# A change to a kernel

A Trainium2 kernel in raw Bass. Each change is traced through the code before it is run; then its result is given, and at the end why.

## The inputs

From the reference program:

~~~python
kernel_name = 'mk_recurrent_d1_jaxref_r8_b316b1'
~~~

The reference program's inputs, by name, type and shape:

~~~text
L0_attn_u: float32 [4, 256, 256]
L0_attn_W_in: float32 [1156, 256]
L0_attn_W_conv: float32 [640, 1, 4]
L0_attn_b_conv: float32 [640]
L0_attn_dt_bias: float32 [4]
L0_attn_A_log: float32 [4]
L0_attn_D: float32 [4]
L0_attn_norm_w: float32 [512]
L0_attn_W_out: float32 [256, 512]
L0_ffn_wg: float32 [256, 8]
L0_ffn_fc1_w: float32 [8, 256, 1024]
L0_ffn_fc1_b: float32 [8, 1024]
L0_ffn_fc2_w: float32 [8, 1024, 256]
L0_ffn_fc2_b: float32 [8, 256]
~~~

## The kernel

This version passes the check below. Parts that the changes do not touch are left out, as marked.

~~~python
from contextlib import ExitStack
import concourse.bass as bass
from concourse import mybir
F32 = mybir.dt.float32
BF16 = mybir.dt.bfloat16
I32 = mybir.dt.int32
U32 = mybir.dt.uint32
F16 = mybir.dt.float16
ALU = mybir.AluOpType
ACT = mybir.ActivationFunctionType
AX_X = mybir.AxisListType.X
P = 128
TAPS = 4
EPS = 1e-5
XN_SCALE = 1024.0
GATE_SCALE = 4096.0
TINY = 2.0 ** -43
EXP1 = float(1 << 23)
DROPPED = float(1 << 20)
def layer(nc, x, w_in_t, w_small, head_params, channel_params, w_out_t,
          fc1_w, fc1_b, fc2_w, fc2_b, out):
    TOKENS, DM = x.shape
    KD = DM // P
    TILES = TOKENS // P
    HEADS = head_params.shape[1] // 3
    DI = w_out_t.shape[0]
    HT = DI // P
    STATE = (w_in_t.shape[1] - 2 * DI - HEADS) // 2
    EXPERTS, _, HIDDEN = fc1_w.shape
    FT = HIDDEN // P
    CHOICES = 2
    Q = CHOICES * TILES
    CAP = CHOICES * TOKENS // EXPERTS
    CH = CAP // P
    SPLIT = (5, 7)
    PARTS = 2
    SPAN = 512
    SPANS = TOKENS // SPAN
    SEQ = 256
    SEQS = TOKENS // SEQ
    NSMALL = HEADS + EXPERTS
    CTILES = HT + 1
    NX = CTILES * SPANS
    EARLY = CTILES
    NCONV = 7
    assert HT == HEADS and STATE == 64 and CH == 2 and KD == 2
    xn_dram = nc.dram_tensor("xn_rows", [TOKENS, PARTS * DM], F16).ap()
    moe_dram = nc.dram_tensor("moe_rows", [TOKENS, DM], F32).ap()
    decay_dram = nc.dram_tensor("decay_rows", [TILES * HEADS, P], F32).ap()
    with ExitStack() as ctx:
        def sb(name, shape, dt=F32):
            return ctx.enter_context(nc.sbuf_tensor(name, shape, dt))
        def sem(name):
            return ctx.enter_context(nc.semaphore(name))
        bank = [ctx.enter_context(nc.psum_tensor(f"bank{i}", [P, 512], F32)) for i in range(8)]
        x_sb = sb("x_sb", [P, TILES, DM])
        xh = sb("xh", [P, TILES, PARTS, DM], F16)
        xn_t = sb("xn_t", [P, KD, TOKENS])
        win = sb("win", [P, KD, w_in_t.shape[1]])
        wsmall = sb("wsmall", [P, KD, NSMALL])
        heads = sb("heads", [P, 3 * HEADS])
        chan = sb("chan", [P, CTILES * TAPS + CTILES + HT])
        taps = sb("taps", [P, CTILES * TAPS])
        wout = sb("wout", [P, HT, DM])
        zs = sb("zs", [P, HT, TOKENS])
        xc = sb("xc", [P, HT, TOKENS])
        bc = sb("bc", [P, TOKENS])
# ... lines 68 to 111 left out
        w1 = sb("w1", [P, 2, KD, HIDDEN])
# ... lines 113 to 119 left out
        w1s = sb("w1s", [P, 2, PARTS, KD, HIDDEN], F16)
# ... lines 121 to 132 left out
        exps = sb("exps", [P, EXPERTS + 1])
        to_half = sb("to_half", [P, EXPERTS + 1])
        fc1_back = sb("fc1_back", [P, EXPERTS + 1])
        eo = sb("eo", [P, 2, CH, DM])
        g_kept = sb("g_kept", [P, HT, SEQ])
        nothing = sb("nothing", [P, 2])
        zeros = eo[:, :, :, :].rearrange("p u h c -> p (u h c)")
        xn = hid[:, 0, :, :].rearrange("p f s -> p (f s)").rearrange("p (t c) -> p t c", c=DM)
        onehot = hid[:, 1, :, :].rearrange("p f s -> p (f s)").bitcast(F16).rearrange("p (q s) -> p q s", q=Q)
        x_tok = xn_t[:, :, :].rearrange("p k t -> p (k t)")[:, 0:2 * HT * P].rearrange(
            "p (c h l) -> p c h l", c=2, h=HT)
        was_conv = conv[:, :, :].rearrange("p j l -> p (j l)")
        def halves(a):
            return a.bitcast(F16).rearrange("p (a f c) -> p a f c", a=PARTS, f=FT)
        hids = halves(x_sb[:, :, :].rearrange("p t c -> p (t c)"))
        win16 = w2[:, 2, :, :].rearrange("p f c -> p (f c)").bitcast(F16)[:, 0:PARTS * KD * CTILES * P].rearrange(
            "p (a k c) -> p a k c", a=PARTS, k=KD)
        xn16_t = x_sb[:, :, :].rearrange("p t c -> p (t c)").bitcast(F16).rearrange(
            "p (a k t) -> p a k t", a=PARTS, k=KD)
        w2s = halves(win[:, :, :].rearrange("p k c -> p (k c)")[:, 0:PARTS * FT * DM // 2])
        s_out = was_conv[:, 4 * SPAN:5 * SPAN].rearrange("p (t c) -> p t c", c=DM)
        junk2 = was_conv[:, 5 * SPAN:7 * SPAN].bitcast(F16)
        was_xh = xh[:, :, :, :].rearrange("p t a c -> p (t a c)").bitcast(F32)
        g = was_xh[:, 0:HT * SEQ].rearrange("p (h l) -> p h l", h=HT)
        gsq = was_xh[:, HT * SEQ:2 * HT * SEQ].rearrange("p (h l) -> p h l", h=HT)
        g_last = w1s[:, 0, 0, :, :].rearrange("p k f -> p (k f)").bitcast(F32).rearrange("p (h l) -> p h l", h=HT)
        gs = [g, g_kept, g, g_last]
        def rows_of(a):
            return a.rearrange("p k f -> p (k f)").rearrange("p (t c) -> p t c", c=DM)
        moe, x_again, moe_s = rows_of(w1[:, 0, :, :]), rows_of(w1[:, 1, :, :]), w2[:, 0, :, :]
        x_loaded = [sem(f"x_loaded{i}") for i in range(2)]
        wsmall_loaded = sem("wsmall_loaded")
        heads_loaded = sem("heads_loaded")
        chan_loaded = sem("chan_loaded")
        b1_loaded = sem("b1_loaded")
        win_loaded = [sem(f"win_loaded{i}") for i in range(2)]
        wout_loaded = sem("wout_loaded")
        w1_loaded = [sem(f"w1_loaded{u}") for u in range(2)]
        w2_loaded = [sem(f"w2_loaded{u}") for u in range(3)]
        b2_loaded = [sem(f"b2_loaded{u}") for u in range(3)]
        zeros_ready = sem("zeros_ready")
        moe_cleared = sem("moe_cleared")
        blanks_ready = sem("blanks_ready")
        masks_ready = sem("masks_ready")
        taps_ready = sem("taps_ready")
        wout_scaled = sem("wout_scaled")
        dve_steps = sem("dve_steps")
        var_ready = sem("var_ready")
# ... lines 181 to 233 left out
        w1_split = sem("w1_split")
# ... lines 235 to 272 left out
        w1_v = fc1_w.rearrange("e (k p) f -> e p k f", p=P)
        w2_v = fc2_w.rearrange("e (f p) d -> e p f d", p=P)
        decay_v = decay_dram.rearrange("(b r) l -> b (r l)", b=SEQS)
        HALF = TILES // 2
        E = EXPERTS
        dt_bias = heads[:, 0:HEADS]
        a_log = heads[:, HEADS:2 * HEADS]
        def d_skip(h):
            return heads[:, 2 * HEADS + h:2 * HEADS + h + 1]
        def tap(c, j):
            return taps[:, c * TAPS + j:c * TAPS + j + 1]
        def conv_bias(c):
            return chan[:, CTILES * TAPS + c:CTILES * TAPS + c + 1]
        def norm_w(h):
            return chan[:, CTILES * TAPS + CTILES + h:CTILES * TAPS + CTILES + h + 1]
        Z = [(m, n) for n in range(SPANS) for m in range(HT)]
        X = [(m, n) for n in range(SPANS) for m in [HT] + list(range(HT))]
        Z_BANK = [5, 6, 7, 4, 0, 1, 4, 0]
        X_BANK = [5, 6, 7]
        PROJ = [("z", j) for j in range(HT * SPANS)] + [("x", j) for j in range(NX)]
        WARM_UP = 16
        TRANSPOSED, FC1_BANKS, CB_BANK, Y_BANKS = 0, [1, 2, 3, 4], 5, [6, 7]
        S_BANKS = [[TRANSPOSED, TRANSPOSED], [TRANSPOSED, TRANSPOSED], [3, 4], Y_BANKS]
        NB1 = len(FC1_BANKS)
        FIRST_SUMS = bank[3][:, TILES * NSMALL:TILES * NSMALL + 3]
        ROW_SUMS = bank[CB_BANK][:, SEQ + P:SEQ + P + TILES]
        B1_TOTALS = bank[3][:, TILES * NSMALL + 3:TILES * NSMALL + 4 + EXPERTS]
        TURNED = bank[3][0:TILES * HEADS, P:2 * P]
        TABLE = bank[2][:, P:P + CH * 4 * EXPERTS].rearrange("p (h j e) -> p h j e", h=CH, j=4)
        PRODUCTS = [(0, 0), (0, 1), (1, 0)]
        def turned_by_dma(e):
            return 16 * CH * (e // 2 if e % 2 == 0 else (e + 1) // 2)
        def out_rows(b, c):
            at = c * DM if S_BANKS[b][0] == S_BANKS[b][1] else 0
            return bank[S_BANKS[b][c]][:, at:at + DM]
        def proj_index(kind, j):
            return PROJ.index((kind, j)) + 1
        def splits_to(e):
            return SPLIT.index(e) + 1
        block = ctx.enter_context(nc.Block())
        @block.sync
        def _(sp):
            def load_w1(e):
                sp.dma_start(w1[:, e % 2, :, :], w1_v[e:e + 1].rearrange("e p k f -> (e p) k f")
                             ).then_inc(w1_loaded[e % 2], 16)
            def load_w2(e):
                sp.dma_start(w2[:, e % 3, :, :], w2_v[e:e + 1].rearrange("e p f d -> (e p) f d")
                             ).then_inc(w2_loaded[e % 3], 16)
                sp.dma_start(b2[:, e % 3, :], fc2_b[e:e + 1].to_broadcast([P, DM])).then_inc(b2_loaded[e % 3], 16)
            def turn_slots(e):
                sp.wait_ge(slots_loaded[e % 2], 32 * (e // 2 + 1))
                if e >= 2:
                    sp.wait_ge(fc1_psum, (e - 1) * FT)
                for h in range(CH):
                    sp.dma_start(slots_t[:, e % 2, :, :, h * P:(h + 1) * P].rearrange("p a k s -> p (a k) s"),
                                 slots[:, e % 2, h, :], transpose=True).then_inc(slots_turned[e % 2], 16)
            def load_decays(b):
                sp.dma_start(decays[:, :, :].rearrange("p h l -> p (h l)"),
                             decay_v[b:b + 1].to_broadcast([P, 2 * HEADS * P])).then_inc(decays_loaded, 16)
# ... lines 332 to 334 left out
            for n in range(2):
                c = slice(n * DI, DI if n == 0 else w_in_t.shape[1])
                sp.dma_start(win[:, :, c], win_v[:, :, c]).then_inc(win_loaded[n], 16)
            load_w1(0)
            load_w1(1)
            sp.wait_ge(zeros_ready, 1)
            for i in range(TOKENS // (4 * P)):
# ... lines 342 to 346 left out
            def turn_xn(i):
                for t in range(i * HALF, (i + 1) * HALF):
                    sp.dma_start(xn16_t[:, :, :, t * P:(t + 1) * P].rearrange("p a k s -> p (a k) s"),
                                 xh[:, t, :, :].rearrange("p a c -> p (a c)"), transpose=True
                                 ).then_inc(xn_turned[i], 16)
            for i in range(2):
                half = slice(i * HALF, (i + 1) * HALF)
                sp.wait_ge(xn_split, (i + 1) * HALF)
                sp.dma_start(xn_v[:, half, :], xh[:, half, :, :].rearrange("p t a c -> p t (a c)")
                             ).then_inc(xn_stored, 16)
            turn_xn(0)
            sp.dma_start(wout[:, :, :], w_out_t.rearrange("(h p) d -> p h d", p=P)).then_inc(wout_loaded, 16)
            sp.wait_ge(w1_split, 1)
            load_w1(2)
            sp.wait_ge(decay_t_ready, 1)
            sp.dma_start(decay_dram, decay_t[:, :]).then_inc(decay_stored, 16)
            turn_slots(1)
            turn_xn(1)
            sp.wait_ge(w1_split, 2)
            load_w1(3)
            sp.wait_ge(decay_stored, 16)
            load_decays(0)
            load_w2(1)
            for e in range(E):
                if e == 0:
                    turn_slots(2)
                    turn_slots(3)
                elif 2 <= e and e + 2 < E:
                    turn_slots(e + 2)
                if e + 4 < E:
                    sp.wait_ge(w1_split, e + 3)
                    load_w1(e + 4)
                if e == 0:
                    sp.wait_ge(proj_psum, len(PROJ))
# ... lines 381 to 384 left out
                if e == E - 3:
                    sp.wait_ge(w1_split, E)
                    sp.dma_start(x_again, x_v).then_inc(x_reloaded, 16)
                if e + 3 < E:
# ... lines 389 to 403 left out
        def _(pool):
            G = nc.gpsimd
# ... lines 406 to 422 left out
            G.iota(token_no[:, :], pattern=[[P, TILES]], base=1, channel_multiplier=1,
                   allow_small_or_imprecise_dtypes=True).then_inc(masks_ready, 1)
            G.memset(nothing[:, :], 0.0).then_inc(masks_ready, 1)
            G.memset(b1_sum[:, 0:1], 0.0).then_inc(b1_blank, 1)
            for t in range(TILES):
# ... lines 428 to 436 left out
            def gather(e):
                if e == 2:
                    pool.wait_ge(slots_t_psum, 1)
                elif e > 2:
                    pool.wait_ge(slots_turned[e % 2], turned_by_dma(e - 2))
                for h in range(CH):
                    G.indirect_dma_start(
                        out=slots[:, e % 2, h, :], out_offset=None, in_=xn_dram,
                        in_offset=bass.IndirectOffsetOnAxis(ap=gather_i[:, h, e:e + 1].bitcast(U32), axis=0),
                        bounds_check=TOKENS - 1, oob_is_err=False).then_inc(slots_loaded[e % 2], 16)
# ... lines 447 to 454 left out
            def scatter(e):
                u = e % 2
                for h in range(CH):
                    if e >= 1:
                        pool.wait_ge(rows_scattered[1 - u][h], 16 * ((e - 1) // 2 + 1))
                for h in range(CH):
                    pool.wait_ge(eo_ready, e * CH + h + 1)
                    G.indirect_dma_start(
                        out=moe_dram,
                        out_offset=bass.IndirectOffsetOnAxis(ap=row_i[:, h, e:e + 1].bitcast(U32), axis=0),
                        in_=eo[:, u, h, :], in_offset=None, bounds_check=TOKENS - 1,
                        oob_is_err=False, compute_op=ALU.add).then_inc(rows_scattered[u][h], 16)
# ... lines 467 to 476 left out
        def _(act):
            A = nc.scalar
# ... lines 479 to 482 left out
            def transposed(t):
                act.wait_ge(xn_t_psum, t + 1)
                A.copy(xn_t[:, :, t * P:(t + 1) * P],
                       bank[t % 2][:, 0:KD * P].rearrange("p (k c) -> p k c", k=KD)).then_inc(xn_t_ready, 1)
            for i in range(2):
                half = slice(i * HALF, (i + 1) * HALF)
                act.wait_ge(var_ready, i + 1)
                A.activation(std[:, half], stat[:, 9, half], ACT.Sqrt, scale=1.0 / XN_SCALE ** 2).then_inc(std_ready, 1)
                act.wait_ge(shift_ready, i + 1)
                for t in range(i * HALF + 1, (i + 1) * HALF, 2):
                    A.activation(xn[:, t, :], x_sb[:, t, :], ACT.Identity, bias=shift[:, t:t + 1],
                                 scale=rstd[:, t:t + 1]).then_inc(xn_ready[1], 1)
                for t in range(i * HALF, (i + 1) * HALF):
                    transposed(t)
            def square_w1(e):
                act.wait_ge(w1_loaded[e % 2], 16 * (e // 2 + 1))
                junk = w1s[:, e % 2, 0, :, :].rearrange("p k f -> p (k f)")
                A.activation(junk, w1[:, e % 2, :, :].rearrange("p k f -> p (k f)"), ACT.Square,
                             accum_out=squares[:, e + 1:e + 2]).then_inc(w1_squared, 1)
            def square_w2(e):
                act.wait_ge(w2_loaded[e % 3], 16 * (e // 3 + 1))
                A.activation(junk2, w2[:, e % 3, :, :].rearrange("p f c -> p (f c)"), ACT.Square,
                             accum_out=squares2[:, e:e + 1]).then_inc(w2_squared, 1)
            def high_w2(e):
                act.wait_ge(scales_ready, e + 1)
                if e > SPLIT[0]:
                    act.wait_ge(fc2_psum, CH * (e - 1))
                A.activation(w2s[:, 0, :, :].rearrange("p f c -> p (f c)"),
                             w2[:, e % 3, :, :].rearrange("p f c -> p (f c)"), ACT.Copy,
                             scale=to_half2[:, e:e + 1]).then_inc(w2_high, 1)
            def high_w1(e):
                act.wait_ge(scales_ready, max(e, 1))
                act.wait_ge(w1_squared, e + 1)
                A.activation(w1s[:, e % 2, 0, :, :].rearrange("p k f -> p (k f)"),
                             w1[:, e % 2, :, :].rearrange("p k f -> p (k f)"), ACT.Copy,
                             scale=to_half[:, e + 1:e + 2]).then_inc(w1_high, 1)
            act.wait_ge(heads_loaded, 16)
            A.activation(a_exp[:, :], a_log, ACT.Exp).then_inc(exp_out_ready, 1)
            act.wait_ge(exp_in_ready, 1)
            A.activation(ex[:, :, :], lg[:, :, :], ACT.Exp, scale=1.0 / XN_SCALE).then_inc(exp_out_ready, 1)
            act.wait_ge(exp_in_ready, 2)
            A.activation(dtw[:, 2, :, :], dtw[:, 1, :, :], ACT.Exp).then_inc(exp_out_ready, 1)
            act.wait_ge(win_loaded[1], 16)
            A.activation(win16[:, 0, :, :], win[:, :, DI:DI + CTILES * P], ACT.Square, accum_out=squares[:, 0:1]
                         ).then_inc(win_squared, 1)
            square_w1(0)
            def silu_z(j):
                m, n = Z[j]
                act.wait_ge(proj_psum, proj_index("z", j))
                A.activation(zs[:, m, n * SPAN:(n + 1) * SPAN], bank[Z_BANK[j]][:, :], ACT.Silu,
                             scale=1.0 / XN_SCALE).then_inc(z_ready, 1)
            def first_tap(j):
                m, _ = X[j]
                if j >= NCONV:
                    act.wait_ge(conv_read, j - NCONV + 1)
                act.wait_ge(taps_ready, 1)
                act.wait_ge(proj_psum, proj_index("x", j))
                A.activation(conv[:, j % NCONV, :], bank[X_BANK[j % 3]][:, :], ACT.Copy, scale=tap(m, TAPS - 1)
                             ).then_inc(tap_ready, 1)
            def conv_silu(j):
                m, n = X[j]
                act.wait_ge(conv_ready, j + 1)
                dst = bc[:, n * SPAN:(n + 1) * SPAN] if m == HT else xc[:, m, n * SPAN:(n + 1) * SPAN]
                A.activation(dst, conv[:, j % NCONV, :], ACT.Silu, bias=conv_bias(m)).then_inc(conv_read, 1)
                if m == HT:
                    act.wait_ge(conv_read, j + 1)
                    act.dma_start(c_low[:, n * SPAN:(n + 1) * SPAN], bc[STATE:2 * STATE, n * SPAN:(n + 1) * SPAN]
                                  ).then_inc(c_moved[n], 16)
# ... lines 551 to 561 left out
            for j in range(3):
                first_tap(j)
            def scale_wout():
                act.wait_ge(wout_loaded, 16)
                for h in range(HT):
                    A.activation(wout[:, h, :], wout[:, h, :], ACT.Copy, scale=norm_w(h)).then_inc(wout_scaled, 1)
            def gelus(e):
                act.wait_ge(scales_ready, max(e, 1))
                if e >= 2:
                    act.wait_ge(fc2_psum, CH * (e - 1))
                for f in range(FT):
                    act.wait_ge(fc1_psum, e * FT + f + 1)
                    A.activation(hid[:, e % 2, f, :], bank[FC1_BANKS[f % NB1]][:, 0:CAP], ACT.Gelu,
                                 bias=b1[:, e, f:f + 1], scale=fc1_back[:, e + 1:e + 2]).then_inc(hid_ready, 1)
            def copy_x(b):
                if b == 0:
                    act.wait_ge(proj_psum, len(PROJ))
                else:
                    act.wait_ge(y_psum, 2 * b)
                for c in range(2):
                    act.wait_ge(xt_psum, 2 * b + c + 1)
                    for h in range(HT):
                        A.activation(x_tok[:, c, h, :], bank[Y_BANKS[c]][:, h * P:(h + 1) * P], ACT.Copy,
                                     scale=dt_sb[:, 2 * b + c, h:h + 1]).then_inc(xt_ready, 1)
            def bias_rows(e):
                u = e % 2
                act.wait_ge(b2_loaded[e % 3], 16 * (e // 3 + 1))
                for h in range(CH):
                    if e >= 2:
                        act.wait_ge(rows_scattered[u][h], 16 * (e // 2))
                    A.activation(eo[:, u, h, :], b2[:, e % 3, :], ACT.Copy, scale=slot_gate[:, h, e:e + 1]
                                 ).then_inc(eo_biased, 1)
            def square_g(b):
                if b:
                    act.wait_ge(gsum_ready, b)
                for i in range(2):
                    act.wait_ge(g_ready, 2 * b + i + 1)
                    A.square(gsq[:, 2 * i:2 * i + 2, :], gs[b][:, 2 * i:2 * i + 2, :]).then_inc(gsq_ready, 1)
            def copy_s(b):
                act.wait_ge(s_psum, 2 * b + 2)
                for c in range(2):
                    A.copy(s_out[:, 2 * b + c, :], out_rows(b, c)).then_inc(s_ready, 1)
            def silu_moe(i):
                t = slice(2 * i, 2 * i + 2)
                act.wait_ge(moe_loaded[i], 16)
                A.activation(moe_s[:, t, :], moe[:, t, :], ACT.Silu).then_inc(moe_silu, 1)
# ... lines 608 to 611 left out
            for e in range(E):
# ... lines 613 to 617 left out
                    gelus(e + 1)
                if e == 2:
                    bias_rows(2)
                if e == 0:
                    act.wait_ge(moe_cleared, 16 * TOKENS // (4 * P))
                    act.wait_ge(gates_known, 1)
                    bias_rows(0)
                if e == 1:
                    square_w1(3)
                    scale_wout()
                if e + 2 < E:
                    high_w1(e + 2)
                if e + 1 in SPLIT:
                    high_w2(e + 1)
                if e == 0:
                    first_tap(5)
                    first_tap(6)
                    conv_silu(0)
                    conv_silu(1)
                    first_tap(7)
                    for j in range(2, 5):
                        conv_silu(j)
                    first_tap(8)
                    first_tap(9)
                    A.activation(nothing[:, 1:2], nothing[:, 0:1], ACT.Gelu)
                if e == 1:
                    bias_rows(1)
                if 1 <= e and e + 3 < E:
                    square_w1(e + 3)
                if e + 2 in SPLIT:
                    square_w2(e + 2)
                if e == 3:
                    bias_rows(3)
                if 3 <= e and e + 1 < E:
                    bias_rows(e + 1)
                if e == 2:
                    for j in range(5, NX):
                        conv_silu(j)
                    A.activation(nothing[:, 1:2], nothing[:, 0:1], ACT.Gelu)
                    square_g(0)
                if e in (3, 5):
                    square_g(e // 2)
            copy_x(SEQS - 1)
            A.activation(nothing[:, 1:2], nothing[:, 0:1], ACT.Silu)
            square_g(SEQS - 1)
            for i in range(4):
# ... lines 664 to 668 left out
        def _(dve):
            V = nc.vector
            chained = [0]
            def step(ins):
                chained[0] += 1
                ins.then_inc(dve_steps, 1)
            def link(ins):
                step(ins)
                dve.wait_ge(dve_steps, chained[0])
            def stats(i):
                dve.wait_ge(x_loaded[i], 16)
                for t in range(i * HALF, (i + 1) * HALF):
                    step(V.bn_stats(bn[:, t, :], x_sb[:, t, :]))
                dve.wait_ge(dve_steps, chained[0])
                for t in range(i * HALF, (i + 1) * HALF):
                    step(V.bn_aggr(mv[:, t, :], bn[:, t, :]))
                dve.wait_ge(dve_steps, chained[0])
                half = slice(i * HALF, (i + 1) * HALF)
                V.tensor_scalar(stat[:, 9, half], mv[:, half, 1], EPS, None, ALU.add).then_inc(var_ready, 1)
            def normalise(i):
                half = slice(i * HALF, (i + 1) * HALF)
                dve.wait_ge(std_ready, i + 1)
                link(V.reciprocal(rstd[:, half], std[:, half]))
                V.scalar_tensor_tensor(shift[:, half], mv[:, half, 0], -1.0, rstd[:, half], ALU.mult, ALU.mult
                                       ).then_inc(shift_ready, 1)
                for t in range(i * HALF, (i + 1) * HALF, 2):
                    V.tensor_scalar(xn[:, t, :], x_sb[:, t, :], mv[:, t, 0:1], rstd[:, t:t + 1],
                                    ALU.subtract, ALU.mult).then_inc(xn_ready[0], 1)
# ... lines 697 to 702 left out
            def over_e(a):
                return a.unsqueeze(2).to_broadcast([P, a.shape[1], EXPERTS])
# ... lines 705 to 715 left out
            def r(ins):
                r_count[0] += 1
                ins.then_inc(router_steps, 1)
            def d(ins):
                d_count[0] += 1
                ins.then_inc(dt_steps, 1)
            def after_r():
                dve.wait_ge(router_steps, r_count[0])
            def after_d():
                dve.wait_ge(dt_steps, d_count[0])
# ... lines 726 to 806 left out
            def one_hot(first, end):
                for q in range(first, end):
                    V.tensor_scalar(onehot[:, q, :], slot_no[:, :], pos[:, q:q + 1], None, ALU.is_equal
                                    ).then_inc(onehot_ready, 1)
# ... lines 811 to 825 left out
            def power(to, exponents, slope, at_zero):
                return V.tensor_scalar(to.bitcast(I32), exponents.bitcast(I32), slope * EXP1,
                                       float(127 + at_zero) * EXP1, ALU.mult, ALU.add)
            def first_scales():
                dve.wait_ge(sums_psum, 1)
                V.tensor_copy(b1_total[:, :], B1_TOTALS).then_inc(b1_read, 1)
                dve.wait_ge(b1_read, 1)
                V.tensor_tensor(sums[:, 0:3], FIRST_SUMS, b1_total[:, 0:3], ALU.add).then_inc(sums_read, 1)
                dve.wait_ge(sums_read, 1)
                link(V.tensor_scalar(sums[:, 0:3], sums[:, 0:3], TINY, None, ALU.max))
                link(V.tensor_scalar(exps[:, 0:3].bitcast(U32), sums[:, 0:3].bitcast(U32), 24, None,
                                     ALU.logical_shift_right))
                step(power(to_half[:, 0:3], exps[:, 0:3], -1.0, 77))
                link(power(fc1_back[:, 0:3], exps[:, 0:3], 1.0, -77 - 10))
                dve.sem_inc(scales_ready, 1)
# ... lines 841 to 856 left out
            def second_scales(e):
                one, first = slice(e, e + 1), slice(e + 1, e + 2)
                link(V.tensor_scalar(exps2[:, one].bitcast(U32), sums2[:, one].bitcast(U32), 24, None,
                                     ALU.logical_shift_right))
                step(power(to_half2[:, one], exps2[:, one], -1.0, 77))
                step(power(hid_scale[:, one], exps[:, first], -1.0, 77 - 5))
                link(V.tensor_tensor(exp_both[:, one].bitcast(I32), exps[:, first].bitcast(I32),
                                     exps2[:, one].bitcast(I32), ALU.add))
                link(power(fc2_back[:, one], exp_both[:, one], 1.0, -149))
                link(V.tensor_scalar(back_gate[:, :, e], slot_gate[:, :, e], fc2_back[:, one], None, ALU.mult))
            def last_scales():
                e = E - 1
                dve.wait_ge(sums_psum, E)
                V.tensor_scalar(sums2[:, e:E], bank[TRANSPOSED][:, 1:2], TINY, None, ALU.max).then_inc(sums_read, 1)
                dve.wait_ge(sums_read, E)
                second_scales(e)
                dve.sem_inc(scales_ready, 1)
            def split_hidden(e):
                scale = hid_scale[:, e:e + 1]
                for f in range(0, FT, 2):
                    two = hid[:, e % 2, f:f + 2, :]
                    high, low = hids[:, 0, f:f + 2, :], hids[:, 1, f:f + 2, :]
                    dve.wait_ge(hid_ready, e * FT + f + 2)
                    V.tensor_scalar(high, two, scale, None, ALU.mult).then_inc(hid_high, 1)
                    dve.wait_ge(hid_high, (splits_to(e) - 1) * FT // 2 + f // 2 + 1)
                    V.scalar_tensor_tensor(low, two, scale, high, ALU.mult, ALU.subtract).then_inc(hid_split, 1)
            def low_w2(e):
                dve.wait_ge(w2_high, splits_to(e))
                V.scalar_tensor_tensor(w2s[:, 1, :, :].rearrange("p f c -> p (f c)"),
                                       w2[:, e % 3, :, :].rearrange("p f c -> p (f c)"), to_half2[:, e:e + 1],
                                       w2s[:, 0, :, :].rearrange("p f c -> p (f c)"),
                                       ALU.mult, ALU.subtract).then_inc(w2_split, 1)
            def low_w1(e):
                dve.wait_ge(w1_high, e + 1)
                V.scalar_tensor_tensor(w1s[:, e % 2, 1, :, :].rearrange("p k f -> p (k f)"),
                                       w1[:, e % 2, :, :].rearrange("p k f -> p (k f)"), to_half[:, e + 1:e + 2],
                                       w1s[:, e % 2, 0, :, :].rearrange("p k f -> p (k f)"),
                                       ALU.mult, ALU.subtract).then_inc(w1_split, 1)
            def convolve(js):
                for d in range(1, TAPS):
                    for j in js:
                        m, n = X[j]
                        src = bank[X_BANK[j % 3]][:, :].rearrange("p (b l) -> p b l", l=SEQ)
                        acc = conv[:, j % NCONV, :].rearrange("p (b l) -> p b l", l=SEQ)
                        if d == 1:
                            dve.wait_ge(tap_ready, j + 1)
                        else:
                            dve.wait_ge(conv_steps, 2 * js[0] + (d - 2) * len(js) + js.index(j) + 1)
                        V.scalar_tensor_tensor(acc[:, :, d:], src[:, :, 0:SEQ - d], tap(m, TAPS - 1 - d),
                                               acc[:, :, d:], ALU.mult, ALU.add
                                               ).then_inc(conv_steps if d < TAPS - 1 else conv_ready, 1)
            def split_win():
                wide = win[:, :, DI:DI + CTILES * P]
                dve.wait_ge(scales_ready, 1)
                dve.wait_ge(win_squared, 1)
                dve.wait_ge(chan_loaded, 16)
                V.tensor_scalar(win16[:, 0, :, :], wide, to_half[:, 0:1], None, ALU.mult).then_inc(win_high, 1)
                V.tensor_scalar(taps[:, :], chan[:, 0:CTILES * TAPS], fc1_back[:, 0:1], None, ALU.mult
                                ).then_inc(taps_ready, 1)
                dve.wait_ge(win_high, 1)
                V.scalar_tensor_tensor(win16[:, 1, :, :], wide, to_half[:, 0:1], win16[:, 0, :, :],
                                       ALU.mult, ALU.subtract).then_inc(win_split, 1)
            first_scales()
# ... lines 920 to 927 left out
            def turn_first_slots():
                dve.wait_ge(slots_t_psum, 1)
                V.tensor_copy(slots_t[:, 0, :, :, :].rearrange("p a k s -> p (a k s)"),
                              bank[TRANSPOSED][:, :].bitcast(F16)).then_inc(slots_t_ready, 1)
            def scan_mix(b):
                dve.wait_ge(decays_loaded, 16 * (b + 1))
                if b:
                    dve.wait_ge(y_psum, 2 * b)
                for h in range(HEADS):
                    V.tensor_tensor_scan(mix0[:, h, :], decays[:, h, :], ident_row[:, :], 0.0, ALU.mult, ALU.add
                                         ).then_inc(mix_scanned, 1)
                    V.tensor_tensor_scan(mix1[:, h, :], decays[:, h, P:SEQ], ident_row[:, 0:P], 0.0,
                                         ALU.mult, ALU.add).then_inc(mix_scanned, 1)
            def finish_mix(b):
                dve.wait_ge(cb_psum, b + 1)
                dve.wait_ge(mix_scanned, 2 * HEADS * (b + 1))
                V.tensor_tensor(mix0[:, :, :], mix0[:, :, :],
                                bank[CB_BANK][:, 0:SEQ].unsqueeze(1).to_broadcast([P, HEADS, SEQ]), ALU.mult
                                ).then_inc(mix_ready, 1)
                V.tensor_tensor(mix1[:, :, :], mix1[:, :, :],
                                bank[CB_BANK][:, SEQ:SEQ + P].unsqueeze(1).to_broadcast([P, HEADS, P]), ALU.mult
                                ).then_inc(mix_ready, 1)
            def gated(b):
# ... lines 951 to 954 left out
                for i in range(2):
# ... lines 956 to 960 left out
                    two = slice(2 * i, 2 * i + 2)
                    dve.wait_ge(y_read, b * HT + 2 * i + 2)
                    V.tensor_tensor(g[:, two, :], g[:, two, :], zs[:, two, now], ALU.mult).then_inc(g_ready, 1)
            def sum_heads(b):
                dve.wait_ge(gsq_ready, 2 * b + 2)
                V.tensor_tensor(gsq[:, 0:2, :], gsq[:, 0:2, :], gsq[:, 2:4, :], ALU.add).then_inc(gsum_half, 1)
                dve.wait_ge(gsum_half, b + 1)
                if b:
                    dve.wait_ge(rows_summed, 2 * b)
                V.tensor_tensor(gsum[:, :], gsq[:, 0, :], gsq[:, 1, :], ALU.add).then_inc(gsum_ready, 1)
            def expert_rows(e, halves):
                u = e % 2
                dve.wait_ge(eo_biased, CH * (e + 1))
                dve.wait_ge(dve_steps, chained[0])
                for h in halves:
                    dve.wait_ge(fc2_psum, e * CH + h + 1)
                    gate_now = (back_gate if e in SPLIT else slot_gate)[:, h, e:e + 1]
                    V.scalar_tensor_tensor(eo[:, u, h, :], bank[FC1_BANKS[h]][:, 0:DM], gate_now,
                                           eo[:, u, h, :], ALU.mult, ALU.add).then_inc(eo_ready, 1)
            def row_scales(first, end):
                dve.wait_ge(rows_summed, end)
                ms, y_, t_ = (rms[:, k, first:end] for k in range(3))
                V.tensor_scalar(ms, ROW_SUMS[:, first:end], 1.0 / DI, EPS, ALU.mult, ALU.add).then_inc(sums_taken, 1)
                dve.wait_ge(sums_taken, end // 4)
                link(V.tensor_scalar(y_.bitcast(U32), ms.bitcast(U32), 1, None, ALU.logical_shift_right))
                link(V.tensor_scalar(y_.bitcast(I32), y_.bitcast(I32), -1.0, float(0x5F3759DF), ALU.mult, ALU.add))
                for _ in range(3):
                    link(V.tensor_tensor(t_, y_, y_, ALU.mult))
                    link(V.scalar_tensor_tensor(t_, t_, -0.5, ms, ALU.mult, ALU.mult))
                    link(V.scalar_tensor_tensor(y_, t_, 1.5, y_, ALU.add, ALU.mult))
            def multiply(t):
                i = t // 2
                dve.wait_ge(moe_silu, i + 1)
                if i == 0:
                    dve.wait_ge(s_ready, t + 1)
                elif i == 1:
                    dve.wait_ge(s_psum, 4)
                else:
                    dve.wait_ge(s_psum, t + 1)
                rows = s_out[:, t, :] if i == 0 else out_rows(i, t % 2)
                V.scalar_tensor_tensor(moe[:, t, :], rows, rms[:, 1, t:t + 1], moe_s[:, t, :],
                                       ALU.mult, ALU.mult).then_inc(product_ready, 1)
            def add_x(first, end):
                dve.wait_ge(product_ready, end)
                V.tensor_tensor(moe[:, first:end, :], moe[:, first:end, :], x_again[:, first:end, :], ALU.add
                                ).then_inc(out_ready, 1)
# ... lines 1007 to 1075 left out
        def _(pe):
            T = nc.tensor
# ... lines 1078 to 1081 left out
            def small_products(t):
                pe.wait_ge(xn_t_ready, t + 1)
                for k in range(KD):
                    last = T.matmul(bank[3][:, t * NSMALL:(t + 1) * NSMALL], xn_t[:, k, t * P:(t + 1) * P],
                                    wsmall[:, k, :], start=(k == 0), stop=(k == KD - 1))
                return last
# ... lines 1088 to 1101 left out
            def project_x(j):
                m, n = X[j]
                pe.wait_ge(win_split, 1)
                pe.wait_ge(xn_turned[n], 16 * HALF)
                if j < 3:
                    pe.wait_ge(z_ready, j + 1)
                else:
                    pe.wait_ge(conv_ready, j - 2)
                for k in range(KD):
                    for a, b in PRODUCTS:
                        last = T.matmul(bank[X_BANK[j % 3]][:, :], win16[:, a, k, m * P:(m + 1) * P],
                                        xn16_t[:, b, k, n * SPAN:(n + 1) * SPAN],
                                        start=(k == 0 and (a, b) == PRODUCTS[0]),
                                        stop=(k == KD - 1 and (a, b) == PRODUCTS[-1]))
                last.then_inc(proj_psum, 1)
            Z_BEFORE = {4: ("t", 8), 5: ("t", 8), 6: ("z", 3), 7: ("z", 4)}
            def project_z(j):
                m, n = Z[j]
                pe.wait_ge(win_loaded[0], 16)
                pe.wait_ge(xn_t_ready, (n + 1) * HALF)
                if j in Z_BEFORE:
                    what, count = Z_BEFORE[j]
                    pe.wait_ge(xn_t_ready if what == "t" else z_ready, count if what == "t" else count + 1)
                c = m * P
                for k in range(KD):
                    last = T.matmul(bank[Z_BANK[j]][:, :], win[:, k, c:c + P], xn_t[:, k, n * SPAN:(n + 1) * SPAN],
                                    start=(k == 0), stop=(k == KD - 1))
                last.then_inc(proj_psum, 1)
            def place_products():
                pe.wait_ge(hot_ready, 1)
                T.matmul(bank[2][:, 0:Q * EXPERTS], before16[:, :], hot[:, :, :].rearrange("p q e -> p (q e)"),
                         start=True, stop=False)
                for n in range(Q - 1):
                    dst = bank[2][:, (n + 1) * EXPERTS:Q * EXPERTS].rearrange("p (q e) -> p q e", e=EXPERTS)
                    last = T.matmul(dst, ones16[:, :],
                                    hot[:, n, :].unsqueeze(1).to_broadcast([P, Q - 1 - n, EXPERTS]),
                                    start=False, stop=(n == Q - 2))
                last.then_inc(place_psum, 1)
            def table_products():
                pe.wait_ge(hotpay_ready, 1)
                pe.wait_ge(onehot_ready, Q)
                for h in range(CH):
                    for q in range(Q):
                        last = T.matmul(TABLE[:, h, :, :].rearrange("p j e -> p (j e)"),
                                        onehot[:, q, h * P:(h + 1) * P],
                                        hotpay[:, q, :, :].rearrange("p j e -> p (j e)"),
                                        start=(q == 0), stop=(q == Q - 1))
                last.then_inc(table_psum, 1)
            def first_squares():
                pe.wait_ge(exp_in_ready, 2)
                pe.wait_ge(win_squared, 1)
                pe.wait_ge(w1_squared, 2)
                pe.wait_ge(b1_summed, 1)
                pe.wait_ge(b1_blank, 1)
                T.matmul(FIRST_SUMS, ones[:, :], squares[:, 0:3], start=True, stop=True)
                T.matmul(B1_TOTALS, ones[:, :], b1_sum[:, :], start=True, stop=True).then_inc(sums_psum, 1)
            def weight_squares(e):
                pe.wait_ge(sums_read, e - 1)
                if e == 5:
                    pe.wait_ge(s_ready, 2)
                if e - 1 in SPLIT:
                    pe.wait_ge(w2_squared, splits_to(e - 1))
                    last = T.matmul(bank[TRANSPOSED][:, 1:2], ones[:, :], squares2[:, e - 1:e], start=True, stop=True)
                if e < E:
                    pe.wait_ge(w1_squared, e + 1)
                    last = T.matmul(bank[TRANSPOSED][:, 0:1], ones[:, :], squares[:, e + 1:e + 2], start=True, stop=True)
                last.then_inc(sums_psum, 1)
            def turn_decays():
                pe.wait_ge(decay_cut, 1)
                pe.wait_ge(sums_read, 1)
                T.transpose(TURNED, decay[:, :, :, :].rearrange("p b h c -> p (b h c)"), ident[:, :]).then_inc(decay_psum, 1)
            def turn_first_slots():
                pe.wait_ge(slots_loaded[0], 32)
                pe.wait_ge(masks_ready, 3)
                pe.wait_ge(z_ready, 8)
                dst = bank[TRANSPOSED][:, :].bitcast(F16)
                for h in range(CH):
                    for k in range(PARTS * KD):
                        last = T.transpose(dst[:, k * CAP + h * P:k * CAP + (h + 1) * P],
                                           slots[:, 0, h, k * P:(k + 1) * P], ident16[:, :])
                last.then_inc(slots_t_psum, 1)
            def fc1(e, tiles):
                if e == 0:
                    pe.wait_ge(slots_t_ready, 1)
                else:
                    pe.wait_ge(slots_turned[e % 2], turned_by_dma(e))
                pe.wait_ge(w1_split, e + 1)
                for f in tiles:
                    if f >= NB1:
                        pe.wait_ge(hid_ready, e * FT + f - NB1 + 1)
                    elif e >= 2 and f < CH:
                        pe.wait_ge(eo_ready, (e - 2) * CH + f + 1)
                    elif e:
                        pe.wait_ge(hid_ready, (e - 1) * FT + f + NB1 + 1)
                    dst = bank[FC1_BANKS[f % NB1]][:, 0:CAP]
                    for k in range(KD):
                        for a, b in PRODUCTS:
                            last = T.matmul(dst, w1s[:, e % 2, a, k, f * P:(f + 1) * P], slots_t[:, e % 2, b, k, :],
                                            start=(k == 0 and (a, b) == PRODUCTS[0]),
                                            stop=(k == KD - 1 and (a, b) == PRODUCTS[-1]))
                    last.then_inc(fc1_psum, 1)
            def fc2(e, h):
                pe.wait_ge(w2_loaded[e % 3], 16 * (e // 3 + 1))
                if e in SPLIT:
                    pe.wait_ge(w2_split, splits_to(e))
                else:
                    pe.wait_ge(hid_ready, (e + 1) * FT)
                if e + 1 < E:
                    pe.wait_ge(hid_ready, (e + 1) * FT + NB1 + h + 1)
                else:
                    pe.wait_ge(eo_ready, (e - 1) * CH + h + 1)
                dst, rows = bank[FC1_BANKS[h]][:, 0:DM], slice(h * P, (h + 1) * P)
                for f in range(FT):
                    if e in SPLIT:
                        if f % 2 == 0:
                            pe.wait_ge(hid_split, (splits_to(e) - 1) * FT // 2 + f // 2 + 1)
                        for a, b in PRODUCTS:
                            last = T.matmul(dst, hids[:, a, f, rows], w2s[:, b, f, :],
                                            start=(f == 0 and (a, b) == PRODUCTS[0]),
                                            stop=(f == FT - 1 and (a, b) == PRODUCTS[-1]))
                    else:
                        last = T.matmul(dst, hid[:, e % 2, f, rows], w2[:, e % 3, f, :],
                                        start=(f == 0), stop=(f == FT - 1))
                last.then_inc(fc2_psum, 1)
            def channels(b):
                now, later = slice(b * SEQ, (b + 1) * SEQ), slice(b * SEQ + P, (b + 1) * SEQ)
                n = b * SEQ // SPAN
                pe.wait_ge(c_moved[n], 16)
                pe.wait_ge(conv_read, (n + 1) * CTILES)
                if b == 0:
                    pe.wait_ge(conv_ready, NX)
                else:
                    pe.wait_ge(mix_ready, 2 * b)
                T.matmul(bank[CB_BANK][:, 0:SEQ], bc[0:STATE, b * SEQ:b * SEQ + P], c_low[:, now],
# ... lines 1236 to 1238 left out
                for c in range(2):
                    if b:
                        pe.wait_ge(y_read, HT * b)
                    for h in range(HT):
                        last = T.transpose(bank[Y_BANKS[c]][:, h * P:(h + 1) * P],
                                           xc[:, h, b * SEQ + c * P:b * SEQ + (c + 1) * P], ident[:, :])
                    last.then_inc(xt_psum, 1)
            def mixed(b):
                pe.wait_ge(xt_ready, 2 * HT * (b + 1))
                pe.wait_ge(mix_ready, 2 * b + 2)
                for h in range(HEADS):
                    dst = bank[Y_BANKS[h // 2]][:, (h % 2) * SEQ:(h % 2 + 1) * SEQ]
                    T.matmul(dst, x_tok[:, 0, h, :], mix0[:, h, :], start=True, stop=False)
                    last = T.matmul(dst[:, P:SEQ], x_tok[:, 1, h, :], mix1[:, h, :], start=False, stop=True)
                    if h % 2:
                        last.then_inc(y_psum, 1)
            def out_proj(b):
                pe.wait_ge(wout_scaled, HT)
                pe.wait_ge(g_ready, 2 * b + 2)
                if b < 2:
                    pe.wait_ge(sums_read, 4 if b == 0 else E)
                for c in range(2):
                    tokens = slice(c * P, (c + 1) * P)
# ... lines 1262 to 1267 left out
            def row_sums(b):
                pe.wait_ge(gsum_ready, b + 1)
                pe.wait_ge(mix_ready, 2 * max(b, 1) + 2)
                if b == 2:
                    pe.wait_ge(sums_taken, 1)
                for c in range(2):
                    T.matmul(ROW_SUMS[:, 2 * b + c:2 * b + c + 1], gsum[:, c * P:(c + 1) * P], ones[:, 0:1],
                             start=True, stop=True).then_inc(rows_summed, 1)
# ... lines 1276 to 1294 left out
            pe.wait_ge(decay_t_ready, 1)
            fc1(0, range(FT))
            project_x(3)
            project_x(4)
            for e in range(E):
                if e + 1 < E:
                    fc1(e + 1, range(CH))
                    if e not in (1, 3):
                        weight_squares(e + 2)
                    if e in (4, 6):
                        row_sums(e // 2 - 1)
                    fc1(e + 1, range(CH, FT))
                    if e == 3:
                        weight_squares(5)
                if e == 0:
                    project_x(5)
                    project_x(6)
                if e in (2, 3, 5):
                    mixed((e - 1) // 2)
                fc2(e, 0)
                if e == 0:
                    project_x(7)
                if e == 1:
                    weight_squares(3)
                if e == 3:
                    row_sums(0)
                fc2(e, 1)
                if e == 0:
                    project_x(8)
                    project_x(9)
                if e in (1, 2, 4, 6):
                    channels(e // 2)
                if e == 2:
# ... lines 1328 to 1332 left out
def kernel(**inputs):
# ... lines 1334 to 1359 left out
    args = [nc.dram_tensor(k, v.shape, mybir.dt.from_np(v.dtype), kind="ExternalInput").ap() for k, v in arrays.items()]
    args.append(nc.dram_tensor("out", arrays["x"].shape, F32, kind="ExternalOutput").ap())
# ... lines 1362 to 1365 left out
~~~

## The check

Each version is built for the chip and then run in the instruction-level simulator with its race detector on. The run must end, and the outputs must be finite and agree with the reference within bounds. A version can fail by a data race, a semaphore race, a deadlock, NaN or inf, wrong values, a read of memory that it has not written, or a refusal by the build. The simulator fills memory that was never written with NaN and refuses most reads of bytes that still belong to an earlier tile.

## Change 1, to the kernel above

~~~diff
--- before.py
+++ after.py
@@ -33,6 +33,7 @@
     CAP = CHOICES * TOKENS // EXPERTS
     CH = CAP // P
     SPLIT = (5, 7)
+    AHEAD = 2
     PARTS = 2
     SPAN = 512
     SPANS = TOKENS // SPAN
@@ -159,6 +160,13 @@
         gs = [g, g_kept, g, g_last]
         def rows_of(a):
             return a.rearrange("p k f -> p (k f)").rearrange("p (t c) -> p t c", c=DM)
+        def w1_rows(e):
+            if e == AHEAD:
+                return xc[:, :, SPAN:2 * SPAN]
+            return w1[:, e % 2, :, :].rearrange("p k f -> p (k f)")
+        def w1s_rows(e, part):
+            rows = w1s[:, e % 2, part, :, :].rearrange("p k f -> p (k f)")
+            return rows.rearrange("p (h s) -> p h s", h=HT) if e == AHEAD else rows
         moe, x_again, moe_s = rows_of(w1[:, 0, :, :]), rows_of(w1[:, 1, :, :]), w2[:, 0, :, :]
         x_loaded = [sem(f"x_loaded{i}") for i in range(2)]
         wsmall_loaded = sem("wsmall_loaded")
@@ -168,6 +176,7 @@
         win_loaded = [sem(f"win_loaded{i}") for i in range(2)]
         wout_loaded = sem("wout_loaded")
         w1_loaded = [sem(f"w1_loaded{u}") for u in range(2)]
+        w1_early = sem("w1_early")
         w2_loaded = [sem(f"w2_loaded{u}") for u in range(3)]
         b2_loaded = [sem(f"b2_loaded{u}") for u in range(3)]
         zeros_ready = sem("zeros_ready")
@@ -315,6 +324,11 @@
             def load_w1(e):
                 sp.dma_start(w1[:, e % 2, :, :], w1_v[e:e + 1].rearrange("e p k f -> (e p) k f")
                              ).then_inc(w1_loaded[e % 2], 16)
+            def load_early_w1():
+                for k in range(KD):
+                    sp.dma_start(w1_rows(AHEAD)[:, 2 * k:2 * k + 2, :],
+                                 w1_v[AHEAD:AHEAD + 1, :, k:k + 1, :].rearrange("e p k (i s) -> (e p k) i s", i=2)
+                                 ).then_inc(w1_early, 16)
             def load_w2(e):
                 sp.dma_start(w2[:, e % 3, :, :], w2_v[e:e + 1].rearrange("e p f d -> (e p) f d")
                              ).then_inc(w2_loaded[e % 3], 16)
@@ -355,9 +369,7 @@
                 sp.dma_start(xn_v[:, half, :], xh[:, half, :, :].rearrange("p t a c -> p t (a c)")
                              ).then_inc(xn_stored, 16)
             turn_xn(0)
-            sp.dma_start(wout[:, :, :], w_out_t.rearrange("(h p) d -> p h d", p=P)).then_inc(wout_loaded, 16)
-            sp.wait_ge(w1_split, 1)
-            load_w1(2)
+            load_early_w1()
             sp.wait_ge(decay_t_ready, 1)
             sp.dma_start(decay_dram, decay_t[:, :]).then_inc(decay_stored, 16)
             turn_slots(1)
@@ -367,6 +379,7 @@
             sp.wait_ge(decay_stored, 16)
             load_decays(0)
             load_w2(1)
+            sp.dma_start(wout[:, :, :], w_out_t.rearrange("(h p) d -> p h d", p=P)).then_inc(wout_loaded, 16)
             for e in range(E):
                 if e == 0:
                     turn_slots(2)
@@ -495,9 +508,11 @@
                 for t in range(i * HALF, (i + 1) * HALF):
                     transposed(t)
             def square_w1(e):
-                act.wait_ge(w1_loaded[e % 2], 16 * (e // 2 + 1))
-                junk = w1s[:, e % 2, 0, :, :].rearrange("p k f -> p (k f)")
-                A.activation(junk, w1[:, e % 2, :, :].rearrange("p k f -> p (k f)"), ACT.Square,
+                if e == AHEAD:
+                    act.wait_ge(w1_early, 16 * KD)
+                else:
+                    act.wait_ge(w1_loaded[e % 2], 16 * (e // 2 + (e % 2 or e < AHEAD)))
+                A.activation(w1s_rows(e, 0), w1_rows(e), ACT.Square,
                              accum_out=squares[:, e + 1:e + 2]).then_inc(w1_squared, 1)
             def square_w2(e):
                 act.wait_ge(w2_loaded[e % 3], 16 * (e // 3 + 1))
@@ -513,8 +528,7 @@
             def high_w1(e):
                 act.wait_ge(scales_ready, max(e, 1))
                 act.wait_ge(w1_squared, e + 1)
-                A.activation(w1s[:, e % 2, 0, :, :].rearrange("p k f -> p (k f)"),
-                             w1[:, e % 2, :, :].rearrange("p k f -> p (k f)"), ACT.Copy,
+                A.activation(w1s_rows(e, 0), w1_rows(e), ACT.Copy,
                              scale=to_half[:, e + 1:e + 2]).then_inc(w1_high, 1)
             act.wait_ge(heads_loaded, 16)
             A.activation(a_exp[:, :], a_log, ACT.Exp).then_inc(exp_out_ready, 1)
@@ -624,9 +638,10 @@
                     bias_rows(0)
                 if e == 1:
                     square_w1(3)
-                    scale_wout()
                 if e + 2 < E:
                     high_w1(e + 2)
+                if e == 1:
+                    scale_wout()
                 if e + 1 in SPLIT:
                     high_w2(e + 1)
                 if e == 0:
@@ -637,9 +652,9 @@
                     first_tap(7)
                     for j in range(2, 5):
                         conv_silu(j)
+                    A.activation(nothing[:, 1:2], nothing[:, 0:1], ACT.Gelu)
                     first_tap(8)
                     first_tap(9)
-                    A.activation(nothing[:, 1:2], nothing[:, 0:1], ACT.Gelu)
                 if e == 1:
                     bias_rows(1)
                 if 1 <= e and e + 3 < E:
@@ -651,6 +666,7 @@
                 if 3 <= e and e + 1 < E:
                     bias_rows(e + 1)
                 if e == 2:
+                    act.wait_ge(w1_split, AHEAD + 1)
                     for j in range(5, NX):
                         conv_silu(j)
                     A.activation(nothing[:, 1:2], nothing[:, 0:1], ACT.Gelu)
@@ -888,9 +904,7 @@
                                        ALU.mult, ALU.subtract).then_inc(w2_split, 1)
             def low_w1(e):
                 dve.wait_ge(w1_high, e + 1)
-                V.scalar_tensor_tensor(w1s[:, e % 2, 1, :, :].rearrange("p k f -> p (k f)"),
-                                       w1[:, e % 2, :, :].rearrange("p k f -> p (k f)"), to_half[:, e + 1:e + 2],
-                                       w1s[:, e % 2, 0, :, :].rearrange("p k f -> p (k f)"),
+                V.scalar_tensor_tensor(w1s_rows(e, 1), w1_rows(e), to_half[:, e + 1:e + 2], w1s_rows(e, 0),
                                        ALU.mult, ALU.subtract).then_inc(w1_split, 1)
             def convolve(js):
                 for d in range(1, TAPS):
@@ -1212,6 +1226,8 @@
                     pe.wait_ge(eo_ready, (e - 1) * CH + h + 1)
                 dst, rows = bank[FC1_BANKS[h]][:, 0:DM], slice(h * P, (h + 1) * P)
                 for f in range(FT):
+                    if (e, h, f) == (1, 0, FT - 2):
+                        weight_squares(3)
                     if e in SPLIT:
                         if f % 2 == 0:
                             pe.wait_ge(hid_split, (splits_to(e) - 1) * FT // 2 + f // 2 + 1)
@@ -1314,8 +1330,6 @@
                 fc2(e, 0)
                 if e == 0:
                     project_x(7)
-                if e == 1:
-                    weight_squares(3)
                 if e == 3:
                     row_sums(0)
                 fc2(e, 1)
~~~

### Trace

1. Hunks in order.
- `AHEAD = 2`: a constant.
- `w1_rows`, `w1s_rows`: expert 2's raw fc1 weights live in `xc[:, :, SPAN:2 * SPAN]`. Its split halves stay in `w1s` slot 0 under a 3-D view.
- `w1_early`: a new semaphore.
- `load_early_w1`: two DMAs into `xc`.
- SP head: the `wout` load, `wait_ge(w1_split, 1)` and `load_w1(2)` leave; `load_early_w1()` enters. The `wout` load returns after `load_w2(1)`.
- `square_w1`: new waits and the new views.
- `high_w1`: the new views.
- ACT loop: `scale_wout` goes after `high_w1(3)`, the dummy Gelu goes before `first_tap(8)`, and `wait_ge(w1_split, AHEAD + 1)` enters at e = 2.
- `low_w1`: the new views.
- `fc2`: `weight_squares(3)` enters at (1, 0, FT-2) and leaves the main loop.

2. Shapes. `Z_BANK` has 8 entries over HT = 4, so SPANS = 2 and TOKENS = 1024. `g_last` recasts KD*HIDDEN F16 as HT*SEQ = 1024 F32, so HIDDEN = 1024 and FT = 8. One expert's w1 is 2048 floats per partition. `xc[:, :, 512:1024]` is [128, 4, 512], also 2048. The `w1s_rows` view is [128, 4, 512] with flat index h*512+s.

3. Does the load place element (k, f) where the split view expects it? For k = 0 the destination is h 0..1, for k = 1 h 2..3, with f = i*512+s. So h*512+s = k*1024+f, the flat order fc1 reads. The source `w1_v[2:3, :, k:k+1, :]` becomes [128, 2, 512]; e and k are of size 1, so the merge moves no element. Rows are contiguous. Mapping closed.

4. Is `w1_early` a mixed count? Two DMAs add 16 each and the only printed wait is `16 * KD` = 32, the full total, so partial completions cannot satisfy it. The Trainium skill's DMA page warns of overlapping DMAs on one semaphore when a wait is below the sum of the increments; here it is the sum. Closed.

5. `w1_loaded` counts. Slot 0 now receives experts 0, 4, 6: totals 16, 32, 48. The wait formula gives e=0: 0+True = 16; e=4: 2+False = 32; e=6: 48. Slot 1 receives 1, 3, 5, 7: e=1 16, e=3 32, e=5 48, e=7 64. All agree.

6. Who else touches `xc` columns 512..1023? Writers are `conv_silu(j)` with n = 1 and m < 4, that is j = 6..9, all at e == 2. Aliases in omitted allocations cannot be inspected. `channels(0)` and `channels(1)` transpose columns 0..511 only. Batches 2 and 3 wait `conv_read >= 10`.

7. Can `conv_silu(6)` overwrite weights still being read? ACT reads them in `square_w1(2)` and `high_w1(2)`; DVE reads them in `low_w1(2)`, which increments `w1_split` to 3. ACT waits `w1_split >= 3` before j = 5..9. That wait covers DVE's read directly and ACT's own reads through `w1_high`. The DMA write is ordered through `w1_early`. Closed by `act.wait_ge(w1_split, AHEAD + 1)`.

8. Can that wait hang? At e = 1 ACT runs `gelus(2)`, which waits for `fc1_psum` of expert 2; PE issues fc1(2) only after `w1_split >= 3`. The count has therefore arrived before ACT enters e = 2.

9. The removed `wait_ge(w1_split, 1)` also ordered `square_w1(2)`, whose junk goes into `w1s` slot 0, behind `low_w1(0)`. Is that order lost? The call site of `square_w1(2)` is in omitted lines. The old wait proved only that the split was done, not that PE's fc1(0) had read slot 0. The passing version therefore needed another guard against that PE read, and the likely one is `gelus(0)` waiting `fc1_psum >= 8`. PE's fc1(0) itself waits `w1_split >= 1`, so such a guard also covers the DVE read. What remains is only the omitted placement.

10. Does SP running ahead expose anything else? The next operations are the decay store after `decay_t_ready`, `turn_slots(1)` after `slots_loaded`, and `turn_xn(1)`. The last writes `xn16_t` over `x_sb`, but `turn_xn(0)` already does so, after `xn_split >= 8`. `load_w1(3)` has its own `w1_split >= 2`. `load_w1(4)` waits `w1_split >= 3`, which includes the last read of `w1` slot 0 by `low_w1(0)`. All transposes stay on the SP queue, so no second transposing stream appears.

11. The late `wout` load: `scale_wout` waits `wout_loaded >= 16` at ACT e = 1. SP reaches the DMA after `w1_split >= 2` and `decay_stored`; the adjacent `load_w2(1)` and `load_decays(0)` add no wait of their own. None of those needs ACT past e = 1, since `high_w1(1)` precedes fc1(1). `out_proj` still waits `wout_scaled`.

12. `high_w1(3)` before `scale_wout`: it waits `scales_ready >= 3`, fed by `weight_squares(3)`. That matmul waits `w1_squared >= 4`, from `square_w1(3)`, issued earlier on ACT. No link depends on `wout`. The DVE code for these scales is partly left out. `bias_rows(1)` followed `high_w1(3)` before as well, so that relation is unaltered.

13. `weight_squares(3)` inside fc2(1, 0) at f = 6. The open group is in `bank[1]`; the new product goes to `bank[0]`. The PSUM page of the Trainium skill says a starting matmul clears bits only in its own bank, so the partial sum in bank 1 survives. `last` is local to each function, and f = 6, 7 set it again. Its waits: `sums_read >= 2`, already needed before `high_w1(2)` and so before fc1(2); and `w1_squared >= 4`, from ACT after `gelus(2)`. `gelus(2)` needs `fc2_psum >= 2`, expert 0 only, and fc1(2), which PE has issued. `square_w1(3)` needs load 3 on SP, free of fc2(1). No cycle. `sums_psum` still reaches 3 in order.

14. Dummy Gelu: it reads `nothing[:, 0:1]`, set by Pool at start, and has no wait. By this point ACT has waited on `gates_known` and expert 0's products, long after the routing. The direct `masks_ready` wait is not printed. The taps have their own waits, so moving them after it changes no value.

15. Operands: Square with a multi-dimensional input and an accumulator is the form of the `win_squared` instruction; fp32 SBUF inputs and F16 SBUF output are legal for ACT and DVE. The change adds no SBUF buffer, only one semaphore.

16. Weighing: the riskiest access is expert 2's weights in `xc`, closed against the convolutions by the `w1_split >= 3` wait and on the other side by `w1_early >= 32`. Residual doubt lies in the omitted place of `square_w1(2)` and omitted aliases. The forecast is that the version passes.

Verdict before the run: it passes the check (chance of passing: 86 in 100).

### Result

The version passed the check. It also gave the right result on a Trainium2 chip.

## Why change 1 passed

A near version deadlocked:

~~~text
DeadlockException: Deadlock detected!
simulate(): machine quiescent with 17 timeline(s) still parked — deadlock:
  Core 0: ACT waits for SP, SP waits for PE, PE waits for ACT.
  Core 0: ACT is stuck at I-465 (Activation, kernel.py:515): w1_loaded0 (Sem109) is 16 and must be >= 32. SP I-100 (DMACopy, kernel.py:325) would add 16, but comes 2 instructions after I-97, where SP is stuck; 1 more instruction would add t
~~~

From that version to this one:

~~~diff
--- before.py
+++ after.py
@@ -34,5 +34,5 @@
     CH = CAP // P
     SPLIT = (5, 7)
-    EARLY = 2
+    AHEAD = 2
     PARTS = 2
     SPAN = 512
@@ -162,10 +162,10 @@
             return a.rearrange("p k f -> p (k f)").rearrange("p (t c) -> p t c", c=DM)
         def w1_rows(e):
-            if e == EARLY:
+            if e == AHEAD:
                 return xc[:, :, SPAN:2 * SPAN]
             return w1[:, e % 2, :, :].rearrange("p k f -> p (k f)")
         def w1s_rows(e, part):
             rows = w1s[:, e % 2, part, :, :].rearrange("p k f -> p (k f)")
-            return rows.rearrange("p (h s) -> p h s", h=HT) if e == EARLY else rows
+            return rows.rearrange("p (h s) -> p h s", h=HT) if e == AHEAD else rows
         moe, x_again, moe_s = rows_of(w1[:, 0, :, :]), rows_of(w1[:, 1, :, :]), w2[:, 0, :, :]
         x_loaded = [sem(f"x_loaded{i}") for i in range(2)]
@@ -327,6 +327,6 @@
             def load_early_w1():
                 for k in range(KD):
-                    sp.dma_start(w1_rows(EARLY)[:, 2 * k:2 * k + 2, :],
-                                 w1_v[EARLY:EARLY + 1, :, k:k + 1, :].rearrange("e p k (i s) -> (e p k) i s", i=2)
+                    sp.dma_start(w1_rows(AHEAD)[:, 2 * k:2 * k + 2, :],
+                                 w1_v[AHEAD:AHEAD + 1, :, k:k + 1, :].rearrange("e p k (i s) -> (e p k) i s", i=2)
                                  ).then_inc(w1_early, 16)
             def load_w2(e):
@@ -509,8 +509,8 @@
                     transposed(t)
             def square_w1(e):
-                if e == EARLY:
+                if e == AHEAD:
                     act.wait_ge(w1_early, 16 * KD)
                 else:
-                    act.wait_ge(w1_loaded[e % 2], 16 * (e // 2 + (e % 2 or e < EARLY)))
+                    act.wait_ge(w1_loaded[e % 2], 16 * (e // 2 + (e % 2 or e < AHEAD)))
                 A.activation(w1s_rows(e, 0), w1_rows(e), ACT.Square,
                              accum_out=squares[:, e + 1:e + 2]).then_inc(w1_squared, 1)
@@ -667,5 +667,5 @@
                     bias_rows(e + 1)
                 if e == 2:
-                    act.wait_ge(w1_split, EARLY + 1)
+                    act.wait_ge(w1_split, AHEAD + 1)
                     for j in range(5, NX):
                         conv_silu(j)
~~~

`AHEAD = 2` is read only when the block functions run, so it must still be 2 then. The risk is a later rebinding in `layer`, which already contains `EARLY = CTILES`, with CTILES = HT + 1 = 5. The new name is bound once, so expert 2 takes `act.wait_ge(w1_early, 16 * KD)`, that is 32, and both early DMAs supply it.

The near version wrote `EARLY = 2`, and the existing line then rebound it to 5. `square_w1(2)` therefore took the other branch: 16 * (2 // 2 + (0 or 2 < 5)) = 32 on `w1_loaded[0]`. Only `load_w1(0)` had added 16. The message gives exactly that: `w1_loaded0` is 16 and must be >= 32. The next increment comes from SP's I-100, likely `load_w1(4)`, behind I-97. The message says SP waits for PE and PE for ACT; it does not name the line where SP or PE stands.

The deciding rule comes from the code: Python closures read the last binding of a name. With AHEAD, the slot 0 waits are 16, 32, 48 for experts 0, 4, 6, matching the loads. Reuse of `xc` is held by `act.wait_ge(w1_split, AHEAD + 1)`, which is 3.

The trace in hindsight. The forecast was right. Step 5 decided it: recounted, slot 0 gives 16, 32, 48 and slot 1 gives 16, 32, 48, 64, as it says. The gap is that no step checked whether the new constant is rebound in `layer`. `EARLY = CTILES` was printed, and steps 1 and 5 took AHEAD as 2 without looking for a second binding, which does hold. Step 9 rested on the left-out call of `square_w1(2)`, step 6 on unseen aliases of `xc`, and step 12 partly on left-out DVE code; the pass settles these in the simulator, and the chip run gave the right result.

To carry over. When a change adds a named constant to a long function whose nested functions read it later, search the whole function for another binding of that name. Then recompute each semaphore threshold from the value in force when those functions run.
